# Four-layer mixed attention and feed-forward network over a resident activation tensor

A Trainium2 kernel in raw Bass, and a series of changes to it. Each change is traced through the code, then its result is given.

The kernel keeps the activations resident in SBUF as `X` and carries them through four layers of attention and feed-forward work, most preceded by a `layernorm` built on `stats`. Each part is a stage of named steps; `step` queues a piece of work on one engine together with the steps it must wait for, where `@-1` names the previous turn. Each compute engine of a stage has a counting semaphore, its steps marked late have a separate one for each level of `late` and run that many turns behind, each load or group of loads has its own, and `ends` gives the full totals that close a stage. PE matmuls and transposes go to eight PSUM banks, Activation and Vector evacuate them, Pool does SBUF elementwise work, and the sync engine issues the loads. Buffers are carved from per-layer arenas, and some, such as those over `XT`, reuse bytes that an earlier step has finished with.

## The inputs

The reference program's inputs, by name, type and shape:

~~~text
x: float32 [16, 128, 256]
ctx_2048: float32 [16, 128, 256]
itok_BxS_0_1023: int32 [16, 128]
g_xattn: float32 [4]
g_ffn: float32 [4]
L0_xattn_ssm_kernel: float32 [16, 256]
L0_xattn_D: float32 [16]
L0_ffn_gate_w: float32 [8, 256]
L0_ffn_expert_gate: float32 [8, 176, 256]
L0_ffn_expert_up: float32 [8, 176, 256]
L0_ffn_expert_down: float32 [8, 256, 176]
L0_ffn_shared_gate: float32 [352, 256]
L0_ffn_shared_up: float32 [352, 256]
L0_ffn_shared_down: float32 [256, 352]
L1_xattn_ln_w: float32 [256]
L1_xattn_ln_b: float32 [256]
L1_xattn_wq: float32 [2048, 256]
L1_xattn_wq_scale: float32 []
L1_xattn_q_in_scale: float32 [256]
L1_xattn_wqx: float32 [2048, 256]
L1_xattn_wqx_scale: float32 []
L1_xattn_qx_in_scale: float32 [256]
L1_xattn_wk: float32 [1024, 256]
L1_xattn_wk_scale: float32 []
L1_xattn_k_in_scale: float32 [256]
L1_xattn_wv: float32 [1024, 256]
L1_xattn_wv_scale: float32 []
L1_xattn_v_in_scale: float32 [256]
L1_xattn_w_kv_x: float32 [2048, 256]
L1_xattn_qln_w: float32 [128]
L1_xattn_qln_b: float32 [128]
L1_xattn_kln_w: float32 [128]
L1_xattn_kln_b: float32 [128]
L1_xattn_qxln_w: float32 [128]
L1_xattn_qxln_b: float32 [128]
L1_xattn_kxln_w: float32 [128]
L1_xattn_kxln_b: float32 [128]
L1_xattn_wproj: float32 [256, 4096]
L1_xattn_proj_w_scale: float32 []
L1_xattn_proj_in_scale: float32 []
L1_xattn_proj_smooth: float32 [4096]
L1_ffn_gate_w: float32 [16, 256]
L1_ffn_Wg: float32 [16, 256, 128]
L1_ffn_Wu: float32 [16, 256, 128]
L1_ffn_Wd: float32 [16, 128, 256]
L1_ffn_sWg: float32 [256, 256]
L1_ffn_sWu: float32 [256, 256]
L1_ffn_sWd: float32 [256, 256]
L2_xattn_W_kvc: float32 [256, 64]
L2_xattn_W_dq: float32 [256, 96]
L2_xattn_W_uq: float32 [96, 2048]
L2_xattn_W_qr: float32 [96, 1024]
L2_xattn_W_uk: float32 [64, 2048]
L2_xattn_W_kr: float32 [64, 64]
L2_xattn_W_uv: float32 [64, 2048]
L2_xattn_W_o: float32 [2048, 256]
L2_ffn_w1: float32 [1024, 256]
L2_ffn_w2: float32 [1024, 256]
L2_ffn_w3: float32 [256, 1024]
L3_xattn_gamma: float32 []
L3_ffn_factors: float32 [8, 256, 256]
L3_ffn_bias: float32 [256]
~~~

## The kernel

This version passes the check below. Parts that the changes do not touch are left out, as marked.

~~~python
from contextlib import ExitStack
import numpy as np
import concourse.bass as bass
from concourse import mybir
F32 = mybir.dt.float32
BF16 = mybir.dt.bfloat16
F32R = mybir.dt.float32r
U16 = mybir.dt.uint16
ALU = mybir.AluOpType
ACT = mybir.ActivationFunctionType
AXX = mybir.AxisListType.X
P = 128
B = 16
D = 256
KT = D // P
T = B * P
BANK = 512
ARENA = 43500
LN_EPS = 1e-5
ENGINES = ("pe", "act", "dve", "pool", "sp")
def bc(ap, axis, n):
    a = ap.unsqueeze(axis)
    return a.to_broadcast([n if k == axis else s for k, s in enumerate(a.shape)])
class Steps:
# ... lines 25 to 30 left out
    def step(self, engine, name, after, work, late=False, group=None):
        late = int(late)
        key = (group or name) if engine == "sp" else engine + (f"_late{late}" if late else "")
        if key not in self.sems:
            self.sems[key] = self.ctx.enter_context(self.nc.semaphore(f"{self.label}_{key}".replace(".", "_")))
            self.per[key], self.credit[key], self.owner[key] = 0, 0, engine
        inc = 16 if engine == "sp" else 1
        self.per[key] += inc
        assert name not in self.place, name
        self.place[name] = (key, None if group else self.per[key])
        if isinstance(after, str):
            after = after.split()
        refs = []
        for ref in after:
            ref, _, lag = ref.partition("@")
            refs.append((ref, -int(lag) if lag else 0))
        self.queues[engine].append((name, refs, work, late, key, inc))
    def chain(self, engine, name, after, works, late=False):
        for n, work in enumerate(works):
            mine = name if n == len(works) - 1 else f"{name}:{n}"
            self.step(engine, mine, after if n == 0 else [f"{name}:{n - 1}"], work, late)
# ... lines 52 to 60 left out
    def ends(self):
        return [(self.sems[k], (self.turns + self.credit[k]) * self.per[k]) for k in self.sems]
    def emit(self, engine, eng, first_waits):
# ... lines 64 to 71 left out
        def issue(turns):
            made = {}
            for _, refs, work, late, key, inc in queue:
# ... lines 75 to 84 left out
                for k, value in need.items():
# ... lines 86 to 88 left out
                    eng.wait_ge(self.sems[k], i * self.per[k] + value)
                work(eng, i + add if add else i).then_inc(self.sems[key], inc)
        most = max(late for _, _, _, late, _, _ in queue)
        if self.turns == 1:
# ... lines 93 to 98 left out
        for over in range(most):
            issue({n: (self.turns - 1, over + 1 - n) for n in range(over + 1, most + 1)})
def back(name, g, k, n):
    return f"{name}.{g - k}" if g >= k else f"{name}.{(g - k) % n}@-{-((g - k) // n)}"
def build(nc, A, out):
    ctx = ExitStack()
    with ctx:
        def sb(name, shape, dt=F32):
            return ctx.enter_context(nc.sbuf_tensor(name, shape, dt))
        X = sb("x_resident", [P, B, D])
        XT = sb("xn_T", [P, KT, T])
# ... lines 110 to 119 left out
        banks = [ctx.enter_context(nc.psum_tensor(f"bank{n}", [P, BANK], F32)) for n in range(8)]
        class Carve:
            def __init__(self, label, size=None, dt=F32, scope=None, tensor=None):
# ... lines 123 to 127 left out
                self.tensor = scope.enter_context(nc.sbuf_tensor(f"{label}_arena", [P, self.size], dt))
                room.append(-self.size)
                scope.callback(room.remove, -self.size)
            def __call__(self, shape, dt=None, parts=P):
                dt = dt or self.dt
                n = int(np.prod(shape)) // (2 if dt == BF16 else 1)
                ap = self.tensor[0:parts, self.at:self.at + n]
                self.at += n + n % 2
# ... lines 136 to 145 left out
        def stage(label, turns=1):
            s = Steps(nc, ctx, label, turns)
            stages.append(s)
            return s
        def load(s, name, dst, src, group="loads"):
            s.step("sp", name, "", lambda e, i: e.dma_start(dst, src), group=group)
        def load_ahead(label, buffers):
            s = stage(label)
            s.apart = True
            for name in buffers:
                load(s, name, buffers[name], A[name])
            return s
        s = stage("start")
        for n in range(4):
            group = slice(4 * n, 4 * n + 4)
            load(s, f"x.{n}", X[:, group, :], A["x"][group].rearrange("b s d -> s b d"), group=f"x{n}")
        load(s, "ident", ident[:, :], A["ident"])
        load(s, "g", g_raw[:, :], A["gates"])
        s.step("dve", "neg_half", "", lambda e, i: e.memset(neg_half[:, :], -0.5))
        s.step("act", "tanh", "g", lambda e, i: e.activation(gates[:, :], g_raw[:, :], ACT.Tanh))
        s.step("dve", "identb", "ident", lambda e, i: e.tensor_copy(identb[:, :], ident[:, :]))
        def rstd_steps(s, name, after, var, y, t2, eps):
            s.step("dve", f"{name}_v", after, lambda e, i: e.tensor_scalar(var, var, eps, None, ALU.add))
            s.step("pool", f"{name}_p", f"{name}_v", lambda e, i: e.tensor_tensor(y, var, neg_half[:, :], ALU.pow))
            s.chain("dve", name, f"{name}_p", [
                lambda e, i: e.tensor_tensor(t2, y, y, ALU.mult),
                lambda e, i: e.tensor_tensor(t2, t2, var, ALU.mult),
                lambda e, i: e.tensor_scalar(t2, t2, -0.5, 1.5, ALU.mult, ALU.add),
                lambda e, i: e.tensor_tensor(y, y, t2, ALU.mult)])
        def count(s, name, after, b, late=False):
            s.step("dve", name, after, lambda e, i: e.bn_stats(stats[:, b(i), :], X[:, b(i), :]), late)
        for b in range(B):
            count(s, f"bn.{b}", f"x.{b // 4}", lambda i, b=b: b)
        def layernorm(label, kind="once", transposed=True, counted=True):
            if not counted:
                s = stage(label + "_stat", B)
                count(s, "bn", "", lambda i: i)
            s = stage(label + "_rstd")
            me, mo, ve, vo = stats[:, :, 1], stats[:, :, 4], stats[:, :, 2], stats[:, :, 5]
            dif, m2, var, t2, y2, var2 = (ln_t[:, n, :] for n in range(6))
            s.step("dve", "sum", "", lambda e, i: e.tensor_tensor(mean[:, :], me, mo, ALU.add))
            s.step("dve", "dif", "", lambda e, i: e.tensor_tensor(dif, me, mo, ALU.subtract))
            s.step("dve", "m2", "", lambda e, i: e.tensor_tensor(m2, ve, vo, ALU.add))
            s.step("dve", "mean", "sum", lambda e, i: e.tensor_scalar(mean[:, :], mean[:, :], 0.5, None, ALU.mult))
            s.step("dve", "d2", "dif", lambda e, i: e.scalar_tensor_tensor(t2, dif, 0.25, dif, ALU.mult, ALU.mult))
            s.step("dve", "var", "m2 d2", lambda e, i: e.scalar_tensor_tensor(var, m2, 1.0 / D, t2, ALU.mult, ALU.add))
            s.step("dve", "keep", "var", lambda e, i: e.tensor_copy(var2, var))
            rstd_steps(s, "r", "keep", var, rstd[:, :], t2, LN_EPS)
            if kind != "once":
                s.chain("dve", "vr", "r", [
                    lambda e, i: e.tensor_tensor(var2, var2, rstd[:, :], ALU.mult),
                    lambda e, i: e.tensor_tensor(var2, var2, rstd[:, :], ALU.mult)])
                rstd_steps(s, "r2", "vr", var2, y2, t2, LN_EPS if kind == "twice" else 1e-6)
                s.step("dve", "rr", "r2", lambda e, i: e.tensor_tensor(rstd[:, :], rstd[:, :], y2, ALU.mult))
            if not transposed:
                return
            s = stage(label + "_T", B // 4)
            for j in range(4):
                ps = banks[j][:, 0:D]
                s.step("dve", f"norm.{j}", f"tr.{j}@-1", lambda e, i, j=j: e.tensor_scalar(
                    xnorm[:, j, :], X[:, 4 * i + j, :], mean[:, bass.ds(4 * i + j, 1)], rstd[:, bass.ds(4 * i + j, 1)],
                    ALU.subtract, ALU.mult))
                def tr(e, i, j=j, ps=ps):
                    for k in range(KT):
                        r = e.transpose(ps[:, k * P:(k + 1) * P], xnorm[:, j, k * P:(k + 1) * P], ident[:, :])
                    return r
                s.step("pe", f"tr.{j}", f"norm.{j} evac.{j}@-1", tr)
                s.step("act", f"evac.{j}", f"tr.{j}", lambda e, i, j=j, ps=ps: e.copy(
                    XT[:, :, bass.ds((4 * i + j) * P, P)], ps.rearrange("p (k t) -> p k t", k=KT)))
        def l0_attention():
            H, HD = 16, 8
            c = Carve("l0a")
            ctxT = c([KT, B, P])
            R = c([KT, B, P])
            toep = c([2, 2, P])
            toep_d = c([2, 2, P])
            dskip = c([H])
            KV = c([2, KT, B * HD * HD])
            Z = c([2, BANK])
            ahead = load_ahead("l0a_load", {"ctxT": ctxT, "l0_D": dskip})
            layernorm("l0a")
            s = stage("l0a", H // 2)
            s.needs = [ahead]
            for j in range(2):
                load_T = lambda e, i, j=j: e.dma_start(toep[:, j, :, :], A["l0_toep"][2 * i + j])
                s.step("sp", f"toep.{j}", f"diag.{j}@-1", load_T)
                def diag(e, i, j=j):
                    e.tensor_copy(toep_d[:, j, 1, :], toep[:, j, 1, :])
                    return e.scalar_tensor_tensor(toep_d[:, j, 0, :], ident[:, :], dskip[:, bass.ds(2 * i + j, 1)],
                                                  toep[:, j, 0, :], ALU.mult, ALU.add)
                s.step("dve", f"diag.{j}", f"toep.{j} conv.{j}.3@-1", diag)
                for lt in range(KT):
                    def kv(e, i, j=j, lt=lt):
                        head = ctxT[:, lt, :, bass.ds((2 * i + j) * HD, HD)]
                        return e.tensor_tensor(KV[:, j, lt, :].rearrange("p (b i j) -> p b i j", b=B, i=HD),
                                               bc(head, 3, HD), bc(head, 2, HD), ALU.mult)
                    s.step("pool", f"kv.{j}.{lt}", f"conv.{j}.3@-1", kv)
                for half in range(2):
                    for lt in range(KT):
                        n = 2 * half + lt
                        def conv(e, i, j=j, half=half, lt=lt, n=n):
                            cols = slice(half * BANK, (half + 1) * BANK)
                            for src in range(lt + 1):
                                r = e.matmul(banks[4 * j + n][:, :], toep_d[:, j, lt - src, :], KV[:, j, src, cols],
                                             start=src == 0, stop=src == lt)
                            return r
                        s.step("pe", f"conv.{j}.{n}", f"diag.{j} kv.{j}.1 zq.{j}.{n}@-1", conv)
                        def zq(e, i, j=j, half=half, lt=lt, n=n):
                            q = XT[:, lt, :].rearrange("p (b s) -> p b s", b=B)[
                                :, 8 * half:8 * half + 8, bass.ds((2 * i + j) * HD, HD)]
                            return e.tensor_tensor(Z[:, n % 2, :].rearrange("p (b i j) -> p b i j", b=8, i=HD),
                                                   banks[4 * j + n][:, :].rearrange("p (b i j) -> p b i j", b=8, i=HD),
                                                   bc(q, 3, HD), ALU.mult)
                        s.step("dve", f"zq.{j}.{n}", f"conv.{j}.{n}", zq)
                        def red(e, i, j=j, half=half, lt=lt, n=n):
                            return e.tensor_reduce(
                                R[:, lt, 8 * half:8 * half + 8, bass.ds((2 * i + j) * HD, HD)],
                                Z[:, n % 2, :].rearrange("p (b i j) -> p b j i", b=8, i=HD), AXX, ALU.add)
                        s.step("dve", f"red.{j}.{n}", f"zq.{j}.{n}", red)
            s = stage("l0a_add")
            for b in range(B):
                ps = banks[b % 8][:, 0:D]
                def tr(e, i, b=b, ps=ps):
                    for k in range(KT):
                        r = e.transpose(ps[:, k * P:(k + 1) * P], R[:, k, b, :], ident[:, :])
                    return r
                s.step("pe", f"tr.{b}", f"add.{b - 8}" if b >= 8 else "", tr)
                s.step("dve", f"add.{b}", f"tr.{b}", lambda e, i, b=b, ps=ps: e.scalar_tensor_tensor(
                    X[:, b, :], ps, gates[:, 0:1], X[:, b, :], ALU.mult, ALU.add))
            for b in range(B):
                count(s, f"bn.{b}", f"add.{b}", lambda i, b=b: b)
        def moe(label, gate, E, units, subs, M, topk):
            layernorm(label + "_ln")
            c = Carve(label, 6200)
            router = c([KT, E])
            lg = c([B, E])
            pr = c([B, E])
            top8 = c([B, 8])
            rep = c([B, E])
            one_b = c([B])
            two_b = c([B])
            CG = c([units, B])
            WG = [c([KT, subs, 2, M]) for _ in range(2)]
            WD = [c([subs, D]) for _ in range(2)]
            SG = [c([BANK]) for _ in range(2)]
            HT = [c([BANK]) for _ in range(2)]
            cr = Carve(label + "_parts", 17200, F32R)
            XR = [cr([KT, T]) for _ in range(2)]
            WGR = [[cr([KT, subs, 2, M]) for _ in range(2)] for _ in range(2)]
            WDR = [[cr([subs, D]) for _ in range(2)] for _ in range(2)]
            HBR = [[cr([subs, BANK]) for _ in range(2)] for _ in range(2)]
            TERMS = ((0, 0), (0, 1), (1, 0))
            def product(e, out_ap, lhs, rhs, first, last):
                for n, (a, b) in enumerate(TERMS):
                    r = e.matmul(out_ap, lhs(a), rhs(b), start=first and n == 0, stop=last and n == 2)
                return r
            s = stage(label + "_route")
            load(s, "router", router, A[label + "_router"])
            for g in range(4):
                for k in range(KT):
                    cols = slice(g * BANK, (g + 1) * BANK)
                    s.step("act", f"xhi.{g}.{k}", "", lambda e, i, k=k, cols=cols: e.copy(XR[0][:, k, cols], XT[:, k, cols]))
                    s.step("dve", f"xlo.{g}.{k}", f"xhi.{g}.{k}", lambda e, i, k=k, cols=cols: e.tensor_tensor(
                        XR[1][:, k, cols], XT[:, k, cols], XR[0][:, k, cols].bitcast(F32), ALU.subtract))
            def logits(e, i):
                for b in range(B):
                    for k in range(KT):
                        r = e.matmul(banks[0][:, b * E:(b + 1) * E], XT[:, k, b * P:(b + 1) * P], router[:, k, :],
                                     start=k == 0, stop=k == KT - 1)
                return r
            s.step("pe", "logits", "router", logits)
            ps = banks[0][:, 0:B * E].rearrange("p (b e) -> p b e", b=B)
            wide = lambda v: bc(v, 2, E)
            if topk == 2:
                s.chain("dve", "shift", "logits", [
                    lambda e, i: e.tensor_reduce(one_b, ps, AXX, ALU.max),
                    lambda e, i: e.tensor_tensor(lg, ps, wide(one_b), ALU.subtract)])
                s.step("act", "prob", "shift", lambda e, i: e.activation(pr, lg, ACT.Exp))
                s.chain("dve", "probs", "prob", [
                    lambda e, i: e.tensor_reduce(one_b, pr, AXX, ALU.add),
                    lambda e, i: e.reciprocal(one_b, one_b),
                    lambda e, i: e.tensor_tensor(pr, pr, wide(one_b), ALU.mult)])
            else:
                s.step("act", "prob", "logits", lambda e, i: e.activation(pr, ps, ACT.Sigmoid))
                s.step("dve", "probs", "prob", lambda e, i: e.tensor_copy(lg, pr))
            def tops(e, i):
                for b in range(B):
                    r = e.max(top8[:, b, :], pr[:, b, :])
                return r
            s.step("dve", "top", "probs", tops)
            if topk == 8:
                def replace(e, i):
                    for b in range(B):
                        r = e.match_replace(rep[:, b, :], top8[:, b, :], pr[:, b, :], -1.0)
                    return r
                s.chain("dve", "mask", "top", [
                    replace,
                    lambda e, i: e.tensor_scalar(rep, rep, 0.0, None, ALU.is_lt)])
            else:
                s.step("dve", "mask", "top", lambda e, i: e.tensor_tensor(rep, pr, wide(top8[:, :, 1]), ALU.is_ge))
            shared = units - E
            factor, eps = (1.0, 1e-20) if topk == 2 else (2.5, 1e-6)
            s.chain("dve", "weights", "mask", [
                lambda e, i: e.tensor_tensor(pr, pr, rep, ALU.mult),
                lambda e, i: e.tensor_reduce(one_b, pr, AXX, ALU.add),
                lambda e, i: e.tensor_scalar(one_b, one_b, eps, None, ALU.add),
                lambda e, i: e.reciprocal(two_b, one_b),
# ... lines 353 to 357 left out
            G = 8
            def up(gg, sub, late):
                j, g, q = gg // 4, gg % 4, gg * subs + sub
                bg, bu = banks[2 * (q % 2)], banks[2 * (q % 2) + 1]
                cols = slice(g * BANK, (g + 1) * BANK)
                def mm(e, i):
                    for half, bank in ((0, bg), (1, bu)):
                        for k in range(KT):
                            r = product(e, bank[0:M, :], lambda a: WGR[j][a][:, k, sub, half, :],
                                        lambda a: XR[a][:, k, cols], k == 0, k == KT - 1)
                    return r
                free = back("h", q, 2, G * subs)
# ... lines 370 to 372 left out
                s.step("dve", f"h.{q}", f"silu.{q} {back('low', q, 2, G * subs)}",
                       lambda e, i: e.tensor_tensor(HT[q % 2][0:M, :], SG[q % 2][0:M, :], bu[0:M, :], ALU.mult), late)
                s.step("act", f"high.{q}", f"h.{q} {back('down', gg, 2, G)}",
                       lambda e, i: e.copy(HBR[gg % 2][0][0:M, sub, :], HT[q % 2][0:M, :]), late)
            def low(q, late):
                gg, sub = q // subs, q % subs
                hi, lo = HBR[gg % 2]
                s.step("dve", f"low.{q}", f"high.{q}", lambda e, i: e.tensor_tensor(
                    lo[0:M, sub, :], HT[q % 2][0:M, :], hi[0:M, sub, :].bitcast(F32), ALU.subtract), late)
            def down(gg, late):
                j, g = gg // 4, gg % 4
                def mm(e, i):
# ... lines 385 to 389 left out
                    return r
                s.step("pe", f"down.{gg}", f"low.{gg * subs + subs - 1} wds.{j} {back('acc', gg, 2, G)}", mm, late)
                def acc(e, i):
                    for t in range(4):
# ... lines 394 to 396 left out
                    return r
                s.step("dve", f"acc.{gg}", f"down.{gg} {back('acc', gg, 4, G)}", acc, late)
            def split(j):
                s.step("sp", f"wg.{j}", f"wgs.{j}@-1", lambda e, i, j=j: e.dma_start(WG[j], A[label + "_gu"][2 * i + j]))
                s.step("sp", f"wd.{j}", f"wds.{j}@-1", lambda e, i, j=j: e.dma_start(WD[j][0:M], A[label + "_down"][2 * i + j]))
                flat = lambda t: t.rearrange("p a b c d -> p (a b c d)") if len(t.shape) == 5 else t.rearrange("p a b -> p (a b)")
                for name, src, parts, free, m in (("wgs", WG[j], WGR[j], f"up.{(4 * j + 4) * subs - 1}@-1", P),
                                                  ("wds", WD[j], WDR[j], f"down.{4 * j + 3}@-1", M)):
                    src, hi, lo = (flat(t)[0:m] for t in (src, *parts))
                    s.step("act", f"{name}h.{j}", f"{name[:2]}.{j} {free}", lambda e, i, src=src, hi=hi: e.copy(hi, src))
                    s.step("pool", f"{name}.{j}", f"{name}h.{j}", lambda e, i, src=src, hi=hi, lo=lo: e.tensor_tensor(
                        lo, src, hi.bitcast(F32), ALU.subtract))
            for t in range(G):
                if t % 4 == 0:
# ... lines 411 to 416 left out
        def fp8_works(y, e, t, dst):
            return [
# ... lines 419 to 421 left out
                lambda g, i: g.tensor_tensor(t, y, e, ALU.add),
                lambda g, i: g.tensor_tensor(dst, t, e, ALU.subtract)]
        def l1_attention():
            G, NS = 8, 4
            SPAN = [(0, 0, 2 * P), (1, 2 * P, P), (2, 3 * P, P), (3, 4 * P, 2 * P)]
            cr = Carve("l1a_parts", (2 * 4 * G * D + 2 * 4 * P), F32R)
            WP = [cr([4 * G, D]) for _ in range(2)]
            CAT = cr([2, 4, P])
            c = Carve("l1a")
            cx = Carve("l1a_xt", KT * T, tensor=XT.rearrange("p k t -> p (k t)"))
            W, WX = kept["l1_w"], kept["l1_wx"]
            in_scale = c([NS, KT])
            scale_inv = c([NS, KT])
            ln_w = c([KT])
            ln_b = c([KT])
            in_mul = c([NS, KT])
            in_add = c([NS, KT])
            w_scale = c([6])
            head_w = c([4])
            head_b = c([4])
            smooth = c([G, 4])
            coef = c([2])
            halves = [t[:, at:at + 2 * G * D].rearrange("p (h d) -> p h d", d=D) for t, at in ((cx.tensor, 0), (c.tensor, c.at))]
            XQ = c([NS, KT, P])
            YQ, EQ, TQ = (c([NS * KT * P], BF16) for _ in range(3))
            CN = c([KT, P])
            CX = c([KT, P])
            RAW = cx([4, 6, P])
            V = c([G, 2, P])
            xn = c([D])
            XB = c([KT, P])
            st = c([2, 6, 6])
            tiny = c([2, 8, 6])
            QT = c([2, 6, P])
            negmax = c([2, 4])
            rowsum = c([2, 4])
            PR = c([2, 4, P])
            PT = cx([2, 4, P])
            YO, EO, TO = (c([4 * P], BF16) for _ in range(3))
            consts = c([5, 6])
            half, per_p, eps6, minus_half, c_15 = (consts[:, n, :] for n in range(5))
            small = {"l1_insc": in_scale, "l1_lnw": ln_w, "l1_lnb": ln_b, "l1_wsc": w_scale, "l1_hw": head_w,
                     "l1_hb": head_b, "l1_smooth": smooth}
            ahead = load_ahead("l1a_load", {**small, "l1_wp0": halves[0], "l1_wp1": halves[1]})
            layernorm("l1a", "twice", transposed=False, counted=False)
            s = stage("l1a_prep")
            s.needs = [ahead, ahead_of["l1"]]
            for n, v in enumerate((0.5, 1.0 / P, LN_EPS, -0.5, 1.5)):
                s.step("dve", f"const.{n}", "", lambda e, i, n=n, v=v: e.memset(consts[:, n, :], v))
            for n, at, width in SPAN:
                for k in range(KT):
                    s.step("dve", f"scale.{n}.{k}", "", lambda e, i, n=n, k=k, at=at, width=width: e.tensor_scalar(
                        W[:, k, :, at:at + width], W[:, k, :, at:at + width], in_scale[:, n, k:k + 1],
                        w_scale[:, n:n + 1], ALU.mult, ALU.mult))
            for n, src in enumerate(halves):
                hi, lo = (w[:, 2 * G * n:2 * G * (n + 1), :] for w in WP)
                s.step("act", f"wph.{n}", "", lambda e, i, src=src, hi=hi: e.copy(hi, src))
                s.step("dve" if n else "pool", f"wpl.{n}", f"wph.{n}", lambda e, i, src=src, hi=hi, lo=lo: e.tensor_tensor(
                    lo, src, hi.bitcast(F32), ALU.subtract))
            s.step("dve", "sinv", "", lambda e, i: e.reciprocal(scale_inv, in_scale))
            for dst, src in ((in_mul, ln_w), (in_add, ln_b)):
                s.step("dve", f"in{src is ln_w}", "sinv", lambda e, i, dst=dst, src=src: e.tensor_tensor(
                    dst, scale_inv, bc(src, 1, NS), ALU.mult))
            s.step("dve", "smi", "", lambda e, i: e.reciprocal(smooth, smooth))
            for n in (1, 3):
                s.step("dve", f"ksc.{n}", "", lambda e, i, n=n: e.tensor_scalar(
                    head_w[:, n:n + 1], head_w[:, n:n + 1], P ** -0.5, None, ALU.mult))
                s.step("dve", f"ksb.{n}", "", lambda e, i, n=n: e.tensor_scalar(
                    head_b[:, n:n + 1], head_b[:, n:n + 1], P ** -0.5, None, ALU.mult))
            s.chain("dve", "coef", "", [
                lambda e, i: e.tensor_tensor(coef[:, 0:1], w_scale[:, 4:5], w_scale[:, 5:6], ALU.mult),
                lambda e, i: e.tensor_tensor(coef[:, 0:1], coef[:, 0:1], gates[:, 1:2], ALU.mult)])
            X_SLOT = 3
            s = stage("l1a", B)
            pqkv, pcross, pt0, pt1, pscore, pprob, pout, pacc = banks
            last = G - 1
            tok = lambda ap: ap.rearrange("p n t -> p (n t)")
            prev = lambda name, g, k=1: back(name, g, k, G)
            def normalise_x(late):
                s.step("dve", "xn", "xtr@-1", lambda e, b: e.tensor_scalar(
                    xn, X[:, b, :], mean[:, bass.ds(b, 1)], rstd[:, bass.ds(b, 1)], ALU.subtract, ALU.mult), late)
            def turn_x(before, late):
                def tr(e, b):
                    for k in range(KT):
                        r = e.transpose(pt0[:, k * P:(k + 1) * P], xn[:, k * P:(k + 1) * P], ident[:, :])
                    return r
                s.step("pe", "xtr", f"xn {before}", tr, late)
                s.step("act", "xb", "xtr xq.0@-1", lambda e, b: e.copy(tok(XB), pt0[:, 0:KT * P]), late)
            def scale_inputs(late):
                def affine(e, b):
# ... lines 512 to 516 left out
                    return r
                s.step("act", "xq.0", "xb xq.5@-1", affine, late)
                s.step("sp", "ctx", "cx@-1", lambda e, b: e.dma_start(CN, A["ctxT_b"][b]), late)
            def quantise(n, late):
                work = fp8_works(YQ, EQ, TQ, XQ.rearrange("p n k t -> p (n k t)"))[n - 1]
                s.step("dve", f"xq.{n}", f"xq.{n - 1}" + (f" proj.{last}@-1" if n == 5 else ""), work, late)
                if n == 5:
                    s.step("act", "cx", f"ctx proj.{last}@-1", lambda e, b: e.copy(tok(CX), tok(CN)), late)
            def project(g, late):
                def mm(e, b):
                    for bank, spans in ((pqkv, SPAN[:3]), (pcross, SPAN[3:])):
                        for n, at, width in spans:
                            for k in range(KT):
                                to = at if bank is pqkv else at - 4 * P
                                e.matmul(bank[:, to:to + width], XQ[:, n, k, :], W[:, k, g, at:at + width],
                                         start=k == 0, stop=k == KT - 1)
# ... lines 533 to 536 left out
            def raw(g, late):
                def copy(e, b):
                    for n, bank in enumerate((pqkv, pcross)):
                        e.copy(tok(RAW[:, g % 4, 3 * n:3 * n + 3, :]), bank[:, 0:3 * P])
                        r = e.copy(V[:, g, n, :], bank[:, 3 * P:4 * P])
                    return r
                s.step("act", f"raw.{g}", f"proj.{g} pv.{g}@-1 {prev('tr', g, 4)}", copy, late)
            def sums(g, late, n):
                s.step("dve", f"bn.{g}" if n == 5 else f"bn.{g}:{n}", f"raw.{g} {prev('var', g, 2)}",
                       lambda e, b: e.bn_stats(st[:, g % 2, n, :], RAW[:, g % 4, n, :]), late)
            def statistics(g, late):
# ... lines 548 to 550 left out
                def firsts(e, b):
                    e.tensor_tensor(mean_, me, mo, ALU.add)
                    e.tensor_tensor(dif, me, mo, ALU.subtract)
                    return e.tensor_tensor(m2, ve, vo, ALU.add)
                def seconds(e, b):
                    e.tensor_tensor(mean_, mean_, half, ALU.mult)
                    e.tensor_tensor(m2, m2, per_p, ALU.mult)
                    return e.tensor_tensor(dif, dif, half, ALU.mult)
                def thirds(e, b):
                    e.tensor_tensor(m2, m2, eps6, ALU.add)
                    return e.tensor_tensor(dif, dif, dif, ALU.mult)
                s.chain("pool", f"var.{g}", f"bn.{g} {prev('norm', g, 2)}", [
                    firsts, seconds, thirds,
                    lambda e, b: e.tensor_tensor(var, m2, dif, ALU.add)], late)
                s.step("pool", f"r0.{g}", f"var.{g}", lambda e, b: e.tensor_tensor(r0, var, minus_half, ALU.pow), late)
                def newton(e, b):
                    e.tensor_tensor(nt, r0, r0, ALU.mult)
                    e.tensor_tensor(dif, r0, c_15, ALU.mult)
                    return e.tensor_tensor(m2, var, minus_half, ALU.mult)
                s.chain("pool", f"rstd.{g}", f"r0.{g}", [
                    newton,
                    lambda e, b: e.tensor_tensor(nt, nt, m2, ALU.mult),
# ... lines 573 to 583 left out
                def tr(e, b):
                    for n in range(6):
                        r = e.transpose((pt0 if n < 3 else pt1)[:, (n % 3) * P:(n % 3 + 1) * P], RAW[:, g % 4, n, :], ident[:, :])
                    return r
# ... lines 588 to 605 left out
            def maximum(g, late):
                s.step("dve", f"max.{g}", f"score.{g} {prev('exp', g, 2)}", lambda e, b: e.tensor_reduce(
                    negmax[:, g % 2, :], pscore[:, :].rearrange("p (h t) -> p h t", h=4), AXX, ALU.max, negate=True), late)
# ... lines 609 to 616 left out
            def divide(g, late):
                u = g % 2
                s.step("dve", f"inv.{g}", f"exp.{g}", lambda e, b: e.reciprocal(rowsum[:, u, :], rowsum[:, u, :]), late)
                s.step("pool", f"prob.{g}", f"inv.{g}", lambda e, b: e.tensor_tensor(
                    PR[:, u, :, :], PR[:, u, :, :], bc(rowsum[:, u, :], 2, P), ALU.mult), late)
            def turn_probs(g, late):
                def tr(e, b):
                    for h in range(4):
                        r = e.transpose(pprob[:, h * P:(h + 1) * P], PR[:, g % 2, h, :], ident[:, :])
                    return r
                s.step("pe", f"ptr.{g}", f"prob.{g} {prev('pte', g)}", tr, late)
            def put_probs(g, late):
                s.step("act", f"pte.{g}", f"ptr.{g} {prev('pv', g, 2)}", lambda e, b: e.copy(
                    tok(PT[:, g % 2, :, :]), pprob[:, :]), late)
# ... lines 631 to 658 left out
            def residual(g, late):
                if g == last:
                    s.step("dve", "xadd", f"outp.{g}", lambda e, b: e.scalar_tensor_tensor(
                        X[:, b, :], pacc[:, 0:D], coef[:, 0:1], X[:, b, :], ALU.mult, ALU.add), late)
                    count(s, "bnx", "xadd", lambda b: b, late)
# ... lines 664 to 676 left out
        def l2_attention():
            H, C, QC = 16, 64, 96
            HG = H // 4
# ... lines 680 to 683 left out
            VO = c([H // 2, D])
            seg = c([B])
            CX = c([2, KT, P])
            KC = c([2, P], parts=C)
            KR = c([2, P])
            KS = c([2, P])
            KVC = c([2, C])
            QCT = c([2, P], parts=QC)
            mask = c([2, P], BF16)
            mtmp = c([2, 2, P])
            QA = c([2, 4 * P])
            QB = c([2, 4 * P])
            QR = c([2, 4, P])
            negmax = c([2, 4])
            rowsum = c([2, 4])
            PR = c([2, 4, P])
            PT = c([2, 4, P])
            OC = c([2, 2, P])
# ... lines 702 to 706 left out
            def absorb_q(e, i):
                for h in range(H):
                    r = e.matmul(banks[h // 8][0:QC, (h % 8) * C:(h % 8 + 1) * C], wuqT[:, h, :], wukT[:, h, :],
                                 start=True, stop=True)
                return r
            s.step("pe", "absorb_q", "", absorb_q)
            def put_q(e, i):
                for n in range(2):
                    r = e.tensor_copy(WQ[0:QC, 8 * n:8 * n + 8, 0:C],
                                      banks[n][0:QC, :].rearrange("p (h c) -> p h c", h=8))
                return r
# ... lines 718 to 725 left out
            def put_o(e, i):
                for n in range(4):
                    r = e.tensor_copy(VO[:, 2 * n:2 * n + 2, :].rearrange("p a d -> p (a d)"), banks[2 + n][:, :])
                return r
            s.step("dve", "put_o", "absorb_o", put_o)
            s = stage("l2a", B // 2)
            NG = 2 * HG
# ... lines 733 to 751 left out
                def mm(e, i):
                    e.matmul(pkv[:, 0:P], wkr[0:C, 0, :], KC[0:C, j, :], start=True, stop=True)
                    return e.matmul(pkv[:, P:2 * P], wkr[0:C, 1, :], KC[0:C, j, :], start=True, stop=True)
                s.step("pe", f"krot.{j}", f"kct.{j} {back('kro', j, 1, 2)}", mm)
                def kro(e, i):
                    e.tensor_tensor(KR[:, j, :], pkv[:, 0:P], cosT, ALU.mult)
                    return e.tensor_tensor(KS[:, j, :], pkv[:, P:2 * P], sinT, ALU.mult)
# ... lines 759 to 767 left out
            def keep_values(j):
                s.step("act", f"kvc.{j}", f"lat.{j} pv.{4 * j + 3}@-1",
                       lambda e, i: e.copy(KVC[:, j, :], pprep[:, 2 * P:2 * P + C]))
# ... lines 771 to 778 left out
            def rotate(n, late):
                def rot(e, i):
                    e.tensor_tensor(split(QA[:, n % 2, :]), split(pqa[:, :]), four(cosT), ALU.mult)
                    return e.tensor_tensor(split(QB[:, n % 2, :]), split(pqb[:, :]), four(sinT), ALU.mult)
                s.step("dve", f"rot.{n}", f"q.{n} {prev('qr', n, 2)}", rot, late)
            def rotated(n, late):
                s.step("pool", f"qr.{n}", f"rot.{n} {prev('score', n, 2)}", lambda e, i: e.tensor_tensor(
                    QR[:, n % 2, :, :].rearrange("p h t -> p (h t)"), QA[:, n % 2, :], QB[:, n % 2, :], ALU.add), late)
# ... lines 787 to 794 left out
            def maximum(n, late):
                u = n % 2
                s.chain("dve", f"max.{n}", f"score.{n} {prev('exp', n, 2)}", [
                    lambda e, i: e.tensor_reduce(negmax[:, u, :], split(pscore[:, :]), AXX, ALU.max, negate=True),
                    lambda e, i: e.tensor_scalar(negmax[:, u, :], negmax[:, u, :], scale, None, ALU.mult)], late)
# ... lines 800 to 813 left out
                def tr(e, i):
                    for h in range(4):
                        r = e.transpose(pprob[:, h * P:(h + 1) * P], PR[:, n % 2, h, :], ident[:, :])
                    return r
                s.step("pe", f"ptr.{n}", f"prob.{n} {prev('pte', n)}", tr, late)
            def put_probs(n, late):
                s.step("act", f"pte.{n}", f"ptr.{n} {prev('pv', n, 2)}", lambda e, i: e.copy(
                    PT[:, n % 2, :, :].rearrange("p h t -> p (h t)"), pprob[:, :]), late)
# ... lines 822 to 828 left out
            def put_values(n, late):
                s.step("act", f"oc.{n}", f"pv.{n} {prev('outp', n, 2)}", lambda e, i: e.copy(
                    OC[:, n % 2, :, :].rearrange("p a t -> p (a t)"), pout[:, 0:2 * P]), late)
# ... lines 832 to 855 left out
        def l2_ffn():
            F = 1024
# ... lines 858 to 876 left out
            MAGIC = 1.5 * 2.0 ** 23
# ... lines 878 to 897 left out
            NB = 4
# ... lines 899 to 914 left out
                def xtr(e, i):
                    for k in range(KT):
                        r = e.transpose(pb[0][:, k * P:(k + 1) * P], xq[:, j % 2, k * P:(k + 1) * P], identb[:, :])
                    return r
                s.step("pe", f"xtr.{j}", f"xqr.{j} {prev('xte', j)}", xtr, late)
            def put_x(j, late):
                s.step("act", f"xte.{j}", f"xtr.{j} {prev('up', j, 2)}", lambda e, i: e.copy(
                    xqT[:, j % 2, :, :].rearrange("p k t -> p (k t)"), pb[0][:, 0:KT * P]), late)
# ... lines 923 to 953 left out
                def newton(e, i):
                    e.tensor_tensor(y2, y, y, ALU.mult)
                    return e.tensor_tensor(v2, ms, one(2), ALU.mult)
# ... lines 957 to 964 left out
            def extreme(j, late):
                u = j % 2
                s.step("dve", f"amax.{j}", f"gate.{j} {prev('hs', j, 2)}", lambda e, i: e.tensor_reduce(
                    hs[:, u, 6:7], h[:, u, :], AXX, ALU.max, apply_absolute_value=True), late)
# ... lines 969 to 981 left out
                def htr(e, i):
                    for k in range(F // P):
                        r = e.transpose(pb[5][:, k * P:(k + 1) * P], hq[:, j % 2, k * P:(k + 1) * P], identb[:, :])
                    return r
                s.step("pe", f"htr.{j}", f"hqr.{j} {prev('hte', j)}", htr, late)
            def put_h(j, late):
                s.step("act", f"hte.{j}", f"htr.{j} {prev('down', j, 2)}", lambda e, i: e.copy(
                    hqT[:, j % 2, :, :].rearrange("p k t -> p (k t)"), pb[5][:, 0:F]), late)
            def down(j, late):
                def mm(e, i):
                    for k in range(F // P):
                        r = e.matmul(banks[6][:, 0:D], hqT[:, j % 2, k, :], wq[2][:, k, :], start=k == 0, stop=k == F // P - 1)
                    return r
                s.step("pe", f"down.{j}", f"hte.{j} {prev('xo', j)}", mm, late)
            def residual(j, late):
                s.step("dve", f"xo.{j}", f"down.{j}", lambda e, i: e.scalar_tensor_tensor(
                    X[:, NB * i + j, :], banks[6][:, 0:D], hs[:, j % 2, 9:10], X[:, NB * i + j, :], ALU.mult, ALU.add), late)
                count(s, f"bn.{j}", f"xo.{j}", lambda i: NB * i + j, late)
# ... lines 1000 to 1003 left out
        def l3_attention():
            c = Carve("l3a")
            PAIRS = 4
# ... lines 1007 to 1010 left out
            XQ = c([2, 2, D])
            CK = c([2, D])
            CT = c([2, KT, P])
            CV = c([2, 2, KT, P])
            negmax = c([2, 4])
            rowsum = c([2, 4])
            PR = c([2, 4, D])
            PT = c([2, 2, KT, D])
# ... lines 1019 to 1024 left out
            NP = 2 * PAIRS
# ... lines 1026 to 1033 left out
                def xq(e, i):
                    for o in range(2):
                        r = e.tensor_scalar(XQ[:, j, o, :], xn[:, j, :], even[:, o:o + 1], 0.25, ALU.mult, ALU.mult)
                    return r
                s.step("dve", f"xq.{j}", f"xn.{j} score.{4 * j + 3}@-1", xq, late)
                def cv(e, i):
                    for o in range(2):
                        r = e.tensor_tensor(CV[:, j, o, :, :], CT[:, j, :, :], bc(colm[:, o, :], 1, KT), ALU.mult)
                    return r
# ... lines 1043 to 1072 left out
                def prob(e, i):
                    for m in range(4):
                        r = e.tensor_scalar(PR[:, u, m, :], PR[:, u, m, :], rowsum[:, u, m:m + 1], None, ALU.mult)
                    return r
# ... lines 1077 to 1087 left out
            def put_probs(n, late):
                dst = lambda o: PT[:, n % 2, o, :, :].rearrange("p k q -> p (k q)")
                s.step("act", f"pte0.{n}", f"ptr.{n} {prev('pv', n, 2)}", lambda e, i: e.copy(dst(0), banks[4][:, :]), late)
                s.step("dve", f"pte1.{n}", f"ptr.{n} {prev('pv', n, 2)}", lambda e, i: e.tensor_copy(dst(1), banks[5][:, :]), late)
# ... lines 1092 to 1111 left out
        def l3_ffn():
            RANK = 8
# ... lines 1114 to 1125 left out
            for b in range(B):
                ps = banks[b % 8][:, 0:D]
                s.step("pool", f"addb.{b}", "bias_g", lambda e, i, b=b: e.tensor_tensor(
                    X[:, b, :], X[:, b, :], bias, ALU.add))
                def mm(e, i, b=b, ps=ps):
                    for k in range(KT):
                        r = e.matmul(ps, XT[:, k, b * P:(b + 1) * P], tot[:, 0, k, :], start=k == 0, stop=k == KT - 1)
                    return r
# ... lines 1134 to 1198 left out
def kernel(**inputs):
    import concourse.bacc as _bacc
    from concourse.bass_utils import run_bass_kernel_spmd as _run
    I = {k: np.asarray(v) for k, v in inputs.items()}
    L = layouts(I)
    nc = _bacc.Bacc("TRN2", target_bir_lowering=False, num_devices=1)
    arrays, aps = {}, {}
    for name, a in L.items():
        a = np.ascontiguousarray(a)
        arrays[f"in_{name}"] = a
        aps[name] = nc.dram_tensor(f"in_{name}", a.shape, mybir.dt.from_np(a.dtype), kind="ExternalInput").ap()
    out = nc.dram_tensor("out", (B, P, D), F32, kind="ExternalOutput").ap()
# ... lines 1211 to 1213 left out
def layouts(I):
    spread = lambda v: np.broadcast_to(np.reshape(v, (1, -1)), (P, np.size(v)))
    L = {"x": I["x"], "ident": np.eye(P, dtype=np.float32)}
# ... lines 1217 to 1219 left out
    K = np.concatenate([np.zeros((16, P - 1), np.float32), I["L0_xattn_ssm_kernel"]], 1)
# ... lines 1221 to 1223 left out
    def tiles(w):
        return w.reshape(KT, P, -1).transpose(1, 0, 2)
# ... lines 1226 to 1232 left out
    G = 8
# ... lines 1234 to 1254 left out
    H, C, QC = 16, 64, 96
# ... lines 1256 to 1289 left out
~~~

## The check

Each version is built for the chip and then run in the instruction-level simulator with its race detector on. The run must end, and the outputs must be finite and agree with the reference within bounds. A version can fail by a data race (a PSUM bank conflict among them), a semaphore race, a deadlock, NaN or inf, wrong values, a read of memory that it has not written, or a refusal by the build. The simulator fills memory that was never written with NaN and refuses most reads of bytes that still belong to an earlier tile.

## Change 1, to the kernel above

~~~diff
--- before.py
+++ after.py
@@ -468,16 +468,16 @@
             s.needs = [ahead, ahead_of["l1"]]
             for n, v in enumerate((0.5, 1.0 / P, LN_EPS, -0.5, 1.5)):
                 s.step("dve", f"const.{n}", "", lambda e, i, n=n, v=v: e.memset(consts[:, n, :], v))
+            for n, src in enumerate(halves):
+                hi, lo = (w[:, 2 * G * n:2 * G * (n + 1), :] for w in WP)
+                s.step("act", f"wph.{n}", "", lambda e, i, src=src, hi=hi: e.copy(hi, src))
+                s.step("pool", f"wpl.{n}", f"wph.{n}", lambda e, i, src=src, hi=hi, lo=lo: e.tensor_tensor(
+                    lo, src, hi.bitcast(F32), ALU.subtract))
             for n, at, width in SPAN:
                 for k in range(KT):
                     s.step("dve", f"scale.{n}.{k}", "", lambda e, i, n=n, k=k, at=at, width=width: e.tensor_scalar(
                         W[:, k, :, at:at + width], W[:, k, :, at:at + width], in_scale[:, n, k:k + 1],
                         w_scale[:, n:n + 1], ALU.mult, ALU.mult))
-            for n, src in enumerate(halves):
-                hi, lo = (w[:, 2 * G * n:2 * G * (n + 1), :] for w in WP)
-                s.step("act", f"wph.{n}", "", lambda e, i, src=src, hi=hi: e.copy(hi, src))
-                s.step("dve" if n else "pool", f"wpl.{n}", f"wph.{n}", lambda e, i, src=src, hi=hi, lo=lo: e.tensor_tensor(
-                    lo, src, hi.bitcast(F32), ALU.subtract))
             s.step("dve", "sinv", "", lambda e, i: e.reciprocal(scale_inv, in_scale))
             for dst, src in ((in_mul, ln_w), (in_add, ln_b)):
                 s.step("dve", f"in{src is ln_w}", "sinv", lambda e, i, dst=dst, src=src: e.tensor_tensor(
~~~

The change issues the `wph`/`wpl` split of `halves` ahead of the `scale` steps in `l1a_prep` and puts both `wpl` steps on the pool engine. Two things are to be checked: whether each `wpl` subtraction reads `src` and `hi` only after the load and its `wph` copy have landed, and whether both parts of `WP` are complete before `l1a` reads them or overwrites `halves`.

`load_ahead("l1a_load", ...)` puts seven small tensors and both `halves` in one group, nine loads of 16 increments, so 144. `s.needs = [ahead, ahead_of["l1"]]` still belongs to `l1a_prep`, and `ends` lists that semaphore at its full total, at which the Trainium skill's DMA page says all data has landed. `wph.0` and `wph.1` are Activation's only steps in this stage, counts 1 and 2; `wpl.0` waits for 1 and `wpl.1` for 2. Each subtraction therefore follows its load and its copy.

The two passes write rows 0–15 and 16–31 of the 32 in `WP`, 16 × 256 = 4096 columns each, matching each half. `halves[0]` lies under `RAW` and `PT` (3072 + 1024 columns of `cx`), and `halves[1]` lies under `XQ` and the buffers carved after it, into `V`. All these are written only in stage `l1a`. `step` adds each pool step to `per`, so the pool total in `ends` rises from 1 to 2 and covers `wpl.1`. The `scale` steps write only `W` and read `W`, `in_scale` and `w_scale`, so their order against the split is free.

Verdict: it passes the check.

Result: the version passed the check.

## Change 2, to the kernel above

~~~diff
--- before.py
+++ after.py
@@ -211,7 +211,7 @@
                     return r
                 s.step("pe", f"tr.{j}", f"norm.{j} evac.{j}@-1", tr)
                 s.step("act", f"evac.{j}", f"tr.{j}", lambda e, i, j=j, ps=ps: e.copy(
-                    XT[:, :, bass.ds((4 * i + j) * P, P)], ps.rearrange("p (k t) -> p k t", k=KT)))
+                    XT[:, :, bass.ds((2 * i + j) * P, P)], ps.rearrange("p (k t) -> p k t", k=KT)))
         def l0_attention():
             H, HD = 16, 8
             c = Carve("l0a")
@@ -272,8 +272,6 @@
                 s.step("pe", f"tr.{b}", f"add.{b - 8}" if b >= 8 else "", tr)
                 s.step("dve", f"add.{b}", f"tr.{b}", lambda e, i, b=b, ps=ps: e.scalar_tensor_tensor(
                     X[:, b, :], ps, gates[:, 0:1], X[:, b, :], ALU.mult, ALU.add))
-            for b in range(B):
-                count(s, f"bn.{b}", f"add.{b}", lambda i, b=b: b)
         def moe(label, gate, E, units, subs, M, topk):
             layernorm(label + "_ln")
             c = Carve(label, 6200)
@@ -463,7 +461,7 @@
             small = {"l1_insc": in_scale, "l1_lnw": ln_w, "l1_lnb": ln_b, "l1_wsc": w_scale, "l1_hw": head_w,
                      "l1_hb": head_b, "l1_smooth": smooth}
             ahead = load_ahead("l1a_load", {**small, "l1_wp0": halves[0], "l1_wp1": halves[1]})
-            layernorm("l1a", "twice", transposed=False, counted=False)
+            layernorm("l1a", "twice", transposed=False)
             s = stage("l1a_prep")
             s.needs = [ahead, ahead_of["l1"]]
             for n, v in enumerate((0.5, 1.0 / P, LN_EPS, -0.5, 1.5)):
~~~

The change alters the `XT` column offset in `evac`, drops the `bn` steps from `l0a_add`, and lets the `l1a` layernorm use existing `stats`. Two things are to be checked: whether `evac` puts each of the `B` transposed blocks in its own columns of `XT`, and whether `stats` describes the current `X` at each layernorm that does not count for itself.

Stage `l0a_T` runs `B // 4` = 4 turns, and `evac.j` writes the 128 columns of block `2 * i + j`. Turn 0 writes blocks 0–3, turn 1 blocks 2–5, turn 2 blocks 4–7, turn 3 blocks 6–9. So `evac.0` of turn 1 writes the block of `XT` that `evac.2` of turn 0 wrote.

`evac.0` waits for `tr.0` of its turn. That transpose waits for `norm.0` and `evac.0@-1`, the first of turn 0's four Activation increments; `norm.0` waits for `tr.0@-1`. `evac.2` is the third increment and no link reaches it. The Trainium skill's ScalarE page says back-to-back activations overlap, so queue order does not complete one before the next. The two writes of block 2 race.

Two more faults lie behind it. No turn writes blocks 10–15, and `zq` in stage `l0a` reads them. `l0a_add` changes `X` without a count, so the layernorms that follow, up to the next count, use old `stats`. Both are met in later stages than turn 1 of `l0a_T`.

Verdict: it fails with a data race.

Result: the version failed with a data race.

~~~text
RaceCondition: Single-core race (core 0)
WRITE(xn_T) without proper synchronization with prior op WRITE(xn_T) which is Activation instruction #4, but this WRITE is only synchronized with Activation instructions through #2.
Prior Instruction I-5133 : ACT TensorCopy out=[dt.float32@xn_T_set:R[Activation_tmp_5140][[4096, 128], [2048, 2], [1, 128]]] in=[dt.float32@bank2_set:[[512, 128], [1, 256]]]  update:S[l0a_T_act]++1
Current Instruction I-5109 : ACT TensorCopy out=[dt.float32@xn_T_set:R[Activation_tmp_5116][[4096, 128], [2048, 2], [1, 128]]] in=[dt.float32@bank0_set:[[512, 128], [1, 256]]]  update:S[l0a_T_act]++1
~~~

## Change 3, to the kernel above

~~~diff
--- before.py
+++ after.py
@@ -226,42 +226,49 @@
             layernorm("l0a")
             s = stage("l0a", H // 2)
             s.needs = [ahead]
-            for j in range(2):
-                load_T = lambda e, i, j=j: e.dma_start(toep[:, j, :, :], A["l0_toep"][2 * i + j])
-                s.step("sp", f"toep.{j}", f"diag.{j}@-1", load_T)
-                def diag(e, i, j=j):
+            def operands(j):
+                s.step("sp", f"toep.{j}", f"diag.{j}@-1", lambda e, i: e.dma_start(toep[:, j, :, :], A["l0_toep"][2 * i + j]))
+                def diag(e, i):
                     e.tensor_copy(toep_d[:, j, 1, :], toep[:, j, 1, :])
                     return e.scalar_tensor_tensor(toep_d[:, j, 0, :], ident[:, :], dskip[:, bass.ds(2 * i + j, 1)],
                                                   toep[:, j, 0, :], ALU.mult, ALU.add)
                 s.step("dve", f"diag.{j}", f"toep.{j} conv.{j}.3@-1", diag)
                 for lt in range(KT):
-                    def kv(e, i, j=j, lt=lt):
+                    def kv(e, i, lt=lt):
                         head = ctxT[:, lt, :, bass.ds((2 * i + j) * HD, HD)]
                         return e.tensor_tensor(KV[:, j, lt, :].rearrange("p (b i j) -> p b i j", b=B, i=HD),
                                                bc(head, 3, HD), bc(head, 2, HD), ALU.mult)
                     s.step("pool", f"kv.{j}.{lt}", f"conv.{j}.3@-1", kv)
-                for half in range(2):
-                    for lt in range(KT):
-                        n = 2 * half + lt
-                        def conv(e, i, j=j, half=half, lt=lt, n=n):
-                            cols = slice(half * BANK, (half + 1) * BANK)
-                            for src in range(lt + 1):
-                                r = e.matmul(banks[4 * j + n][:, :], toep_d[:, j, lt - src, :], KV[:, j, src, cols],
-                                             start=src == 0, stop=src == lt)
-                            return r
-                        s.step("pe", f"conv.{j}.{n}", f"diag.{j} kv.{j}.1 zq.{j}.{n}@-1", conv)
-                        def zq(e, i, j=j, half=half, lt=lt, n=n):
-                            q = XT[:, lt, :].rearrange("p (b s) -> p b s", b=B)[
-                                :, 8 * half:8 * half + 8, bass.ds((2 * i + j) * HD, HD)]
-                            return e.tensor_tensor(Z[:, n % 2, :].rearrange("p (b i j) -> p b i j", b=8, i=HD),
-                                                   banks[4 * j + n][:, :].rearrange("p (b i j) -> p b i j", b=8, i=HD),
-                                                   bc(q, 3, HD), ALU.mult)
-                        s.step("dve", f"zq.{j}.{n}", f"conv.{j}.{n}", zq)
-                        def red(e, i, j=j, half=half, lt=lt, n=n):
-                            return e.tensor_reduce(
-                                R[:, lt, 8 * half:8 * half + 8, bass.ds((2 * i + j) * HD, HD)],
-                                Z[:, n % 2, :].rearrange("p (b i j) -> p b j i", b=8, i=HD), AXX, ALU.add)
-                        s.step("dve", f"red.{j}.{n}", f"zq.{j}.{n}", red)
+            def convolve(j, n, late):
+                half, lt = n // 2, n % 2
+                def conv(e, i):
+                    cols = slice(half * BANK, (half + 1) * BANK)
+                    for src in range(lt + 1):
+                        r = e.matmul(banks[4 * j + n][:, :], toep_d[:, j, lt - src, :], KV[:, j, src, cols],
+                                     start=src == 0, stop=src == lt)
+                    return r
+                s.step("pe", f"conv.{j}.{n}", f"diag.{j} kv.{j}.1 zq.{j}.{n}@-1", conv, late)
+            def times_q(j, n, late):
+                half, lt = n // 2, n % 2
+                def zq(e, i):
+                    q = XT[:, lt, :].rearrange("p (b s) -> p b s", b=B)[
+                        :, 8 * half:8 * half + 8, bass.ds((2 * i + j) * HD, HD)]
+                    return e.tensor_tensor(Z[:, n % 2, :].rearrange("p (b i j) -> p b i j", b=8, i=HD),
+                                           banks[4 * j + n][:, :].rearrange("p (b i j) -> p b i j", b=8, i=HD),
+                                           bc(q, 3, HD), ALU.mult)
+                s.step("dve", f"zq.{j}.{n}", f"conv.{j}.{n} {back(f'red.{j}', n, 2, 4)}", zq, late)
+            def reduce_i(j, n, late):
+                half, lt = n // 2, n % 2
+                s.step("dve", f"red.{j}.{n}", f"zq.{j}.{n}", lambda e, i: e.tensor_reduce(
+                    R[:, lt, 8 * half:8 * half + 8, bass.ds((2 * i + j) * HD, HD)],
+                    Z[:, n % 2, :].rearrange("p (b i j) -> p b j i", b=8, i=HD), AXX, ALU.add), late)
+            for j, late in ((1, True), (0, False)):
+                operands(1 - j)
+                for n in range(4):
+                    convolve(j, n, late)
+                for part, n in ((times_q, 0), (times_q, 1), (reduce_i, 0), (times_q, 2), (reduce_i, 1), (times_q, 3),
+                                (reduce_i, 2), (reduce_i, 3)):
+                    part(j, n, late)
             s = stage("l0a_add")
             for b in range(B):
                 ps = banks[b % 8][:, 0:D]
~~~

The change splits the `l0a` loop into functions, runs head `j=1`'s convolution and reduction one pass late, and makes `zq` wait for a `red` of the same `j`. Two things are to be checked: whether each `zq` write to `Z` is ordered after the other head's `red` of that slot, and whether `toep_d` and `KV` stay intact until the late `conv.1` steps have read them.

`Z = c([2, BANK])` is indexed by `n % 2` alone, so both heads share its two slots. On the Vector queue, turn 0 ends with `zq.0.3`, `red.0.2`, `red.0.3`; turn 1 opens with `diag.0` and then the late `zq.1.0` of pass 0. `red.0.2` reads slot 0 and `zq.1.0` writes it. `back(f'red.{j}', n, 2, 4)` gives `red.1.2@-1`, a pass before the first, so nothing is waited for. The other reference, `conv.1.0`, rests on `diag.1` and `kv.1.1`. The furthest earlier Vector wait is `red.0.3`'s on `zq.0.3`, eighth of the turn's ten ordinary increments; `red.0.2` is the ninth. The Trainium skill's VectorE page calls the gap between vector ops no data-visibility fence, so queue order does not replace the wait.

`diag.1` and both `kv.1` steps wait for `conv.1.3@-1`, and matmuls complete in program order, so `toep_d` and `KV` stay intact. The write of `Z` slot 0 races with head 0's read.

Verdict: it fails with a data race.

Result: the version failed with a data race.

~~~text
RaceCondition: Single-core race (core 0)
WRITE(l0a_arena) without proper synchronization with prior op READ(l0a_arena) which is DVE instruction #57, but this WRITE is only synchronized with DVE instructions through #56.
Prior Instruction I-7313 : DVE TensorReduce out=[dt.float32@l0a_arena_set+5120:[[43500, 128], [128, 8], [1, 8]]] in=[dt.float32@l0a_arena_set+13328:[[43500, 128], [64, 8], [1, 8], [8, 8]]] op=AluOpType.add axis=AxisListType.X  update:S[l0a_dve]++1
Current Instruction I-7349 : DVE TensorTensor out=[dt.float32@l0a_arena_set+13328:[[43500, 128], [1, 512]]] in=[dt.float32@bank4_set:[[512, 128], [1, 512]], dt.float32@xn_T_set:R[DVE_tmp_7360][[4096, 128], [128, 8], [1, 8], [0, 8]]] op=AluOpType.mult  update:S[l0a_dve_late1]++1
~~~

## Change 4, to the kernel above

~~~diff
--- before.py
+++ after.py
@@ -226,42 +226,50 @@
             layernorm("l0a")
             s = stage("l0a", H // 2)
             s.needs = [ahead]
-            for j in range(2):
-                load_T = lambda e, i, j=j: e.dma_start(toep[:, j, :, :], A["l0_toep"][2 * i + j])
-                s.step("sp", f"toep.{j}", f"diag.{j}@-1", load_T)
-                def diag(e, i, j=j):
+            def operands(j):
+                s.step("sp", f"toep.{j}", f"diag.{j}@-1", lambda e, i: e.dma_start(toep[:, j, :, :], A["l0_toep"][2 * i + j]))
+                def diag(e, i):
                     e.tensor_copy(toep_d[:, j, 1, :], toep[:, j, 1, :])
                     return e.scalar_tensor_tensor(toep_d[:, j, 0, :], ident[:, :], dskip[:, bass.ds(2 * i + j, 1)],
                                                   toep[:, j, 0, :], ALU.mult, ALU.add)
                 s.step("dve", f"diag.{j}", f"toep.{j} conv.{j}.3@-1", diag)
                 for lt in range(KT):
-                    def kv(e, i, j=j, lt=lt):
+                    def kv(e, i, lt=lt):
                         head = ctxT[:, lt, :, bass.ds((2 * i + j) * HD, HD)]
                         return e.tensor_tensor(KV[:, j, lt, :].rearrange("p (b i j) -> p b i j", b=B, i=HD),
                                                bc(head, 3, HD), bc(head, 2, HD), ALU.mult)
                     s.step("pool", f"kv.{j}.{lt}", f"conv.{j}.3@-1", kv)
-                for half in range(2):
-                    for lt in range(KT):
-                        n = 2 * half + lt
-                        def conv(e, i, j=j, half=half, lt=lt, n=n):
-                            cols = slice(half * BANK, (half + 1) * BANK)
-                            for src in range(lt + 1):
-                                r = e.matmul(banks[4 * j + n][:, :], toep_d[:, j, lt - src, :], KV[:, j, src, cols],
-                                             start=src == 0, stop=src == lt)
-                            return r
-                        s.step("pe", f"conv.{j}.{n}", f"diag.{j} kv.{j}.1 zq.{j}.{n}@-1", conv)
-                        def zq(e, i, j=j, half=half, lt=lt, n=n):
-                            q = XT[:, lt, :].rearrange("p (b s) -> p b s", b=B)[
-                                :, 8 * half:8 * half + 8, bass.ds((2 * i + j) * HD, HD)]
-                            return e.tensor_tensor(Z[:, n % 2, :].rearrange("p (b i j) -> p b i j", b=8, i=HD),
-                                                   banks[4 * j + n][:, :].rearrange("p (b i j) -> p b i j", b=8, i=HD),
-                                                   bc(q, 3, HD), ALU.mult)
-                        s.step("dve", f"zq.{j}.{n}", f"conv.{j}.{n}", zq)
-                        def red(e, i, j=j, half=half, lt=lt, n=n):
-                            return e.tensor_reduce(
-                                R[:, lt, 8 * half:8 * half + 8, bass.ds((2 * i + j) * HD, HD)],
-                                Z[:, n % 2, :].rearrange("p (b i j) -> p b j i", b=8, i=HD), AXX, ALU.add)
-                        s.step("dve", f"red.{j}.{n}", f"zq.{j}.{n}", red)
+            def convolve(j, n, late):
+                half, lt = n // 2, n % 2
+                def conv(e, i):
+                    cols = slice(half * BANK, (half + 1) * BANK)
+                    for src in range(lt + 1):
+                        r = e.matmul(banks[4 * j + n][:, :], toep_d[:, j, lt - src, :], KV[:, j, src, cols],
+                                     start=src == 0, stop=src == lt)
+                    return r
+                s.step("pe", f"conv.{j}.{n}", f"diag.{j} kv.{j}.1 zq.{j}.{n}@-1", conv, late)
+            def times_q(j, n, late):
+                half, lt = n // 2, n % 2
+                def zq(e, i):
+                    q = XT[:, lt, :].rearrange("p (b s) -> p b s", b=B)[
+                        :, 8 * half:8 * half + 8, bass.ds((2 * i + j) * HD, HD)]
+                    return e.tensor_tensor(Z[:, n % 2, :].rearrange("p (b i j) -> p b i j", b=8, i=HD),
+                                           banks[4 * j + n][:, :].rearrange("p (b i j) -> p b i j", b=8, i=HD),
+                                           bc(q, 3, HD), ALU.mult)
+                free = f"red.{j}.{n - 2}" if n >= 2 else f"red.0.{n + 2}" if j else f"red.1.{n + 2}@-1"
+                s.step("dve", f"zq.{j}.{n}", f"conv.{j}.{n} {free}", zq, late)
+            def reduce_i(j, n, late):
+                half, lt = n // 2, n % 2
+                s.step("dve", f"red.{j}.{n}", f"zq.{j}.{n}", lambda e, i: e.tensor_reduce(
+                    R[:, lt, 8 * half:8 * half + 8, bass.ds((2 * i + j) * HD, HD)],
+                    Z[:, n % 2, :].rearrange("p (b i j) -> p b j i", b=8, i=HD), AXX, ALU.add), late)
+            for j, late in ((1, True), (0, False)):
+                operands(1 - j)
+                for n in range(4):
+                    convolve(j, n, late)
+                for part, n in ((times_q, 0), (times_q, 1), (reduce_i, 0), (times_q, 2), (reduce_i, 1), (times_q, 3),
+                                (reduce_i, 2), (reduce_i, 3)):
+                    part(j, n, late)
             s = stage("l0a_add")
             for b in range(B):
                 ps = banks[b % 8][:, 0:D]
~~~

The change runs head `j=1`'s `l0a` convolution and reduction one pass late and gives `zq` a `free` wait that may name the other head's `red`. Two things are to be checked: whether `free` names the latest `red` to read that slot of `Z` in issue order, and whether `diag.1` and `kv.1` overwrite `toep_d` and `KV` only after the late `conv.1` reads.

Per turn the Vector queue holds `diag.0`, head 1's late steps of pass i-1, `diag.1`, then head 0's steps of pass i. Slot 0 of `Z` is thus used by `zq.1.0`, `red.1.0`, `zq.1.2`, `red.1.2` of pass i-1, then by head 0's four of pass i, ending in `red.0.2`, and then by `zq.1.0` of pass i. `free` for `zq.0.0` is `red.1.2@-1`, seventh of eight late increments; for `zq.1.0` it is `red.0.2` of its own pass, ninth of ten ordinary ones. Slot 1 pairs `zq.0.1` with `red.1.3@-1` and `zq.1.1` with `red.0.3`. For `n >= 2`, `red.{j}.{n - 2}` stands earlier in the printed part list. Every wait names the slot's last reader, already queued ahead.

`diag.1` and both `kv.1` steps of pass i wait for `conv.1.3@-1`. PE issues that late step in turn i, before `conv.0`, and matmuls complete in program order, so all four `conv.1` reads are finished. The late matmuls wait for `diag.1` and `kv.1.1` of pass i-1 and the late `zq.1` of pass i-2, all issued a turn before, so no wait circles back.

Verdict: it passes the check.

Result: the version passed the check.
